# A change to a kernel

A Trainium2 kernel in raw Bass. Each change is traced through the code before it is run; then its result is given, and at the end why.

## The inputs

From the reference program:

~~~python
kernel_name = 'mk_flamingo_gated_d4_seqx_r8_8ae23c'
~~~

The reference program's inputs, by name, type and shape:

~~~text
x: float32 [128, 64, 128]
ctx_1024: float32 [128, 64, 128]
mask_BxS_ik0: int32 [128, 64]
mask_Bx1xSxS2_ik1: int32 [128, 1, 64, 64]
mask_BxS2_ik1: int32 [128, 64]
g_xattn: float32 [4]
g_ffn: float32 [4]
L0_xattn_igate_w: float32 [8, 384]
L0_xattn_igate_b: float32 [8]
L0_xattn_fgate_w: float32 [8, 384]
L0_xattn_fgate_b: float32 [8]
L0_xattn_norm_w: float32 [128]
L0_ffn_w1_w: float32 [512, 128]
L0_ffn_w1_s: float32 [512]
L0_ffn_w2_w: float32 [512, 128]
L0_ffn_w2_s: float32 [512]
L0_ffn_h1_w: float32 [512, 512]
L0_ffn_h1_s: float32 [512]
L0_ffn_h2_w: float32 [512, 512]
L0_ffn_h2_s: float32 [512]
L0_ffn_w3_w: float32 [128, 512]
L0_ffn_w3_s: float32 [128]
L1_xattn_wq: float32 [128, 128]
L1_xattn_bq: float32 [128]
L1_xattn_wk: float32 [128, 128]
L1_xattn_bk: float32 [128]
L1_xattn_wv: float32 [128, 128]
L1_xattn_bv: float32 [128]
L1_xattn_wo: float32 [128, 128]
L1_xattn_bo: float32 [128]
L1_ffn_w_gate: float32 [384, 128]
L1_ffn_w_up: float32 [384, 128]
L1_ffn_w_down: float32 [128, 384]
L2_xattn_W_out: float32 [128, 128]
L2_xattn_b_out: float32 [128]
L2_ffn_Wg: float32 [8, 128, 128]
L2_ffn_Wu: float32 [8, 128, 128]
L2_ffn_Wd: float32 [8, 128, 128]
L2_ffn_Wr: float32 [128, 8]
L2_ffn_temperature: float32 [1]
L3_xattn_Wq_w: float32 [128, 128]
L3_xattn_Wq_b: float32 [128]
L3_xattn_Wk_w: float32 [128, 128]
L3_xattn_Wk_b: float32 [128]
L3_ffn_wqkv: float32 [2, 128, 1536]
L3_ffn_q_scale: float32 [2, 64]
L3_ffn_k_scale: float32 [2, 64]
L3_ffn_wo: float32 [2, 512, 128]
L3_ffn_ln_g: float32 [2, 128]
L3_ffn_ln_b: float32 [2, 128]
L3_ffn_w1: float32 [2, 128, 682]
L3_ffn_b1: float32 [2, 682]
L3_ffn_w2: float32 [2, 341, 128]
L3_ffn_b2: float32 [2, 128]
~~~

## The kernel

This version passes the check below. Parts that the changes do not touch are left out, as marked.

~~~python
from contextlib import ExitStack
import numpy as np
import concourse.bass as bass
from concourse import mybir
F32 = mybir.dt.float32
BF16 = mybir.dt.bfloat16
I32 = mybir.dt.int32
I16 = mybir.dt.int16
ALU = mybir.AluOpType
ACT = mybir.ActivationFunctionType
AX = mybir.AxisListType.X
P = 128
S = 64
NB = 128
NT = NB * S // P
PAIRS = NT // 2
CH = 512
# ... lines 18 to 22 left out
def past(n):
    return n + 1
class Stage:
# ... lines 26 to 34 left out
    def sb(self, name, shape, dt=F32):
        return self.stack.enter_context(self.nc.sbuf_tensor(f"{self.name}_{name}", list(shape), dt))
    def two(self, name, shape, dt=F32):
        return [self.sb(f"{name}{j}", shape, dt) for j in range(2)]
    def sem(self, name):
        self.sems.append(self.nc.alloc_semaphore(f"{self.name}_{name}"))
        return self.sems[-1]
    def counter(self, name, start=1):
        sem = self.sem(name)
# ... lines 44 to 47 left out
def at(it, j, lag, work, pairs=PAIRS):
    pair, j = it + (j + lag) // 2, (j + lag) % 2
    if not isinstance(pair, int) or 0 <= pair < pairs:
        work(pair, j)
def steps(eng, step, pairs=PAIRS):
    for it in (-1, 0):
# ... lines 54 to 58 left out
    for it in (pairs - 1, pairs):
# ... lines 60 to 119 left out
def normed(dve, m, dst, t, src=None):
    src = m.X if src is None else src
    return dve.tensor_scalar(dst, src[:, t, :], m.mean[:, bass.ds(t, 1)], m.rstd[:, bass.ds(t, 1)],
                             ALU.subtract, ALU.mult)
def per_head(ap, h, w):
    return ap.rearrange("p (h w) -> p h w", h=h, w=w)
def spread_heads(ap, w):
    return ap[:, :, None].broadcast_to([ap.shape[0], ap.shape[1], w])
def repeat_heads(ap, h):
    return ap[:, None, :].broadcast_to([ap.shape[0], h, ap.shape[1]])
def gated_memory(nc, m, d):
    H, W = 8, 16
    KW = H * S
    with Stage(nc, "gates") as st:
        wq, wk, wv = st.sb("wq", [P, 2 * H]), st.sb("wk", [P, 2 * H]), st.sb("wv", [P, 2 * H])
# ... lines 135 to 222 left out
    with Stage(nc, "memory") as st:
        xn, qT, ctxT = st.two("xn", [P, P]), st.two("qT", [P, P]), st.two("ctxT", [P, P])
# ... lines 225 to 227 left out
        vd = st.two("vd", [P, 2, H // 2, 2, W + 1])
        dmat, cT = st.two("dmat", [P, H, S]), st.two("cT", [P, H // 2, P])
        top, low, den = st.two("top", [P, H]), st.two("low", [P, H]), st.two("den", [P, H])
# ... lines 231 to 235 left out
        ones_set = st.sem("ones_set")
# ... lines 237 to 279 left out
                    dve.tensor_reduce(top[j][:], z, AX, ALU.max).then_inc(e["max_done"][j], 1)
# ... lines 281 to 414 left out
                    dve.tensor_tensor(xs, xs, out[j][:], ALU.add).then_inc(n["added"][j], 1)
# ... lines 416 to 453 left out
        last = normed(dve, m, dst[:, t], first + t)
    return last
def feature_major(nc, m, name, dst, router=None, prefetch=()):
# ... lines 457 to 528 left out
        last = dve.bn_stats(m.S6[:, first + k, :], m.X[:, first + k, :])
    return last
def l0_ffn(nc, m, d, own):
    F = 4
    xnT = own.enter_context(nc.sbuf_tensor("l0f_xnT", [P, NT, P], F32))
# ... lines 534 to 541 left out
    with Stage(nc, "l0f") as st:
# ... lines 543 to 546 left out
        down, scaled_y, added = st.sem2("down"), st.sem2("scaled_y"), st.sem2("added")
# ... lines 548 to 610 left out
def l2_ffn(nc, m, d, own):
    E = 8
    LOWER, UPPER, CENTER = 0.5 - float(np.log(4.0 / 3.0)), 0.5, 1.0 / float(np.e)
    xnT = own.enter_context(nc.sbuf_tensor("l2f_xnT", [P, NT, P], F32))
# ... lines 615 to 684 left out
    with Stage(nc, "l2f") as st:
        gate, hid = st.two("gate", [P, 2, CH]), st.two("hid", [P, 2, CH])
        up, silued, hidden, down = (st.sem2(n) for n in ("up", "silued", "hidden", "down"))
        added = [st.counter(f"added{j}", TPC + 1) for j in range(2)]
# ... lines 689 to 691 left out
        with nc.Block() as block:
# ... lines 693 to 704 left out
            def _(pe):
                def expand(it, e, j):
                    x = xnT[:, bass.ds(it * 8 + 4 * j, TPC), :]
                    pe.wait_ge(added[j], used(it * E + e - 1))
# ... lines 709 to 734 left out
            def _(dve):
# ... lines 736 to 739 left out
                def add(it, e, j):
                    dve.wait_ge(down[j], past(it * E + e + 1))
                    dve.wait_ge(added[j], used(it * E + e))
                    for t in range(TPC):
                        tile = it * 8 + 4 * j + t
                        dve.scalar_tensor_tensor(m.X[:, tile, :], bank(j, e, 0)[:, t * P:t * P + P],
                                                 mix[:, tile, e:e + 1], m.X[:, tile, :],
                                                 ALU.mult, ALU.add).then_inc(added[j], 1)
                def measure(it, j):
                    dve.wait_ge(added[j], used(it * E + E))
# ... lines 750 to 765 left out
def attention16(nc, m, d, name, projected, gate_at):
    H, W = 16, 8
    E = H // 2
    G = E // 2
    n_pair = 2 * (W + 1)
    with Stage(nc, name) as st:
        wo, bo = st.sb("wo", [P, P]), st.sb("bo", [1, P])
        loads = [(wo[:], d[f"{name}_wo"]), (bo[:], d[f"{name}_bo"])]
        if projected:
            wq, wk, wv = st.sb("wq", [P, P]), st.sb("wk", [P, P]), st.sb("wv", [P, P])
# ... lines 776 to 781 left out
            xnT, kT = st.two("xnT", [P, P]), st.two("kT", [P, P])
# ... lines 783 to 790 left out
        vd = st.two("vd", [P, 2, E, 2, W + 1])
        prob, pT = st.two("prob", [P, H, S]), st.two("pT", [P, 2 * G, P])
        top, inv = st.two("top", [P, H]), st.two("inv", [P, H])
        o, oT = st.two("o", [P, P]), st.two("oT", [P, P])
        loaded, masked, ones_set = st.sem("loaded"), st.sem("masked"), st.sem("ones_set")
# ... lines 796 to 801 left out
        A, G0, F = [x[:] for x in m.A], [x[:, 0:CH] for x in m.B], [x[:, CH:2 * CH] for x in m.B]
        k_in = kT if projected else ctxT
        n_masked = 5 if projected else 3
        with nc.Block() as block:
            @block.sync
            def _(sp):
                for tile, src in loads:
                    sp.dma_start(tile, src).then_inc(loaded, 16)
# ... lines 810 to 819 left out
            def _(pool):
                for j in range(2):
                    for b in range(2):
                        pool.tensor_copy(vd[j][:, b, :, :, W], repeat_heads(m.half[:], E)).then_inc(ones_set, 1)
                with pool.Fori(0, PAIRS) as it:
                    for j in range(2):
# ... lines 826 to 829 left out
                        pool.wait_ge(scored[j], past(it))
# ... lines 831 to 843 left out
            def _(dve):
# ... lines 845 to 847 left out
                def keep_v(it, j):
                    dve.wait_ge(q_set[j], past(it + 1))
                    dve.wait_ge(mixed[j], past(it))
                    v = F[j][:, 2 * P:4 * P].rearrange("p (b g u w) -> p b g u w", b=2, g=E, u=2)
                    b_v = bv[:].rearrange("p (g u w) -> p g u w", g=E, u=2)
                    for u in range(2):
                        r = slice(u * S, u * S + S)
                        last = dve.tensor_tensor(vd[j][r, :, :, u, 0:W], v[r, :, :, u],
                                                 b_v[r, None, :, u].broadcast_to([S, 2, E, W]), ALU.add)
                    last.then_inc(values[j], 1)
                def shift(it, j):
                    s = per_head(A[j], H, S)
                    dve.wait_ge(scored[j], past(it + 1))
                    dve.tensor_reduce(top[j][:], s, AX, ALU.max).then_inc(max_done[j], 1)
                    dve.wait_ge(max_done[j], past(it + 1))
# ... lines 863 to 865 left out
                def outputs(it, j):
                    out = G0[j][:, 0:H * (W + 1)].rearrange("p (h w) -> p h w", h=H)
                    dve.wait_ge(mixed[j], past(it + 1))
                    dve.reciprocal(inv[j][:], out[:, :, W]).then_inc(inverted[j], 1)
                    dve.wait_ge(inverted[j], past(it + 1))
# ... lines 871 to 873 left out
                def update(it, j):
                    t = it * 2 + j
                    dve.wait_ge(out_done[j], past(it + 1))
                    dve.scalar_tensor_tensor(m.X[:, t, :], G0[j][:, P:2 * P],
                                             m.tanh_g[:, gate_at:gate_at + 1], m.X[:, t, :],
                                             ALU.mult, ALU.add).then_inc(added[j], 1)
                    dve.wait_ge(added[j], past(it + 1))
                    dve.bn_stats(m.S6[:, t, :], m.X[:, t, :])
                for j in range(2):
                    if projected:
                        dve.memset(vd[j][:, :, :, :, 0:W], 0.0).then_inc(masked, 1)
# ... lines 885 to 892 left out
                dve.wait_ge(ones_set, 4)
# ... lines 894 to 902 left out
            def _(act):
# ... lines 904 to 908 left out
                def copy_x(it, j):
                    act.wait_ge(turned[j], past(it + 1))
                    if projected:
                        act.wait_ge(proj[j], past(it))
                        act.copy(xnT[j][:], F[j][:, 0:P]).then_inc(copied[j], 1)
                    else:
                        act.wait_ge(scored[j], past(it))
                        keep_q(j, lambda dst, src, u: act.copy(dst, src)).then_inc(q_set[j], 1)
                def set_k(it, j):
                    act.wait_ge(turned[j], past(it + 1))
                    act.wait_ge(spread[j], past(it))
                    act.activation(kT[j][:], F[j][:, P:2 * P], ACT.Identity, bias=bk[:]).then_inc(k_set[j], 1)
                def set_q(it, j):
                    act.wait_ge(proj[j], past(it + 1))
                    act.wait_ge(scored[j], past(it))
# ... lines 924 to 934 left out
                def copy_p(it, j):
                    act.wait_ge(p_turned[j], past(it + 1))
                    act.wait_ge(mixed[j], past(it))
                    act.copy(pT[j][:], A[j].rearrange("p (g q) -> p g q", g=2 * G)).then_inc(p_copied[j], 1)
                def copy_o(it, j):
                    act.wait_ge(o_turned[j], past(it + 1))
                    act.wait_ge(out_done[j], past(it))
                    act.copy(oT[j][:], G0[j][:, 0:P]).then_inc(o_copied[j], 1)
# ... lines 943 to 955 left out
            def _(pe):
                def turn_x(it, j):
# ... lines 958 to 968 left out
                    pe.transpose(F[j][:, 0:P], xn[j][:], m.ident[:]).then_inc(turned[j], 1)
# ... lines 970 to 973 left out
                def scores(it, j):
                    pe.wait_ge(p_copied[j], past(it))
# ... lines 976 to 984 left out
                    last.then_inc(scored[j], 1)
# ... lines 986 to 991 left out
                def mix(it, j):
                    pe.wait_ge(p_copied[j], past(it + 1))
                    pe.wait_ge(values[j], past(it + 1))
                    pe.wait_ge(added[j], past(it))
# ... lines 996 to 1004 left out
                def turn_o(it, j):
                    pe.wait_ge(o_done[j], past(it + 1))
                    pe.transpose(G0[j][:, 0:P], o[j][:], m.ident[:]).then_inc(o_turned[j], 1)
                def project_o(it, j):
                    pe.wait_ge(o_copied[j], past(it + 1))
# ... lines 1010 to 1014 left out
                pe.wait_ge(ones_set, 4)
# ... lines 1016 to 1029 left out
def l3_xattn(nc, m, d, own):
    with Stage(nc, "l3x") as st:
# ... lines 1032 to 1035 left out
        xn, xnT, qT, kT = (st.two(n, [P, P]) for n in ("xn", "xnT", "qT", "kT"))
# ... lines 1037 to 1039 left out
        prob, pT = st.two("prob", [P, P]), st.two("pT", [P, P])
        top, total, inv = (st.two(n, [P, 1]) for n in ("top", "total", "inv"))
        loaded, masked, zeroed = st.sem("loaded"), st.sem("masked"), st.sem("zeroed")
        arrived = st.counter("arrived")
        (ctx_in, normed_x, turned, copied, proj, q_set, scored, times, plus, max_done, exped,
         p_turned, p_copied, mixed, inverted, gated, added) = (
            st.sem2(n) for n in ("ctx_in", "normed_x", "turned", "copied", "proj", "q_set", "scored",
                                 "times", "plus", "max_done", "exped", "p_turned", "p_copied", "mixed",
                                 "inverted", "gated", "added"))
        with nc.Block() as block:
            @block.sync
            def _(sp):
                for tile, src in loads:
                    sp.dma_start(tile[:], d[src]).then_inc(loaded, 16)
                parts = 8
                tiles = NT // parts
                with sp.Fori(0, parts) as part:
# ... lines 1057 to 1062 left out
                    for j in range(2):
                        sp.sem_inc(ctx_in[j], tiles // 2)
            @block.vector
            def _(dve):
# ... lines 1067 to 1069 left out
                def weigh(it, j):
                    t = it * 2 + j
                    dve.wait_ge(scored[j], past(it + 1))
                    dve.wait_ge(exped[j], past(it))
                    dve.tensor_tensor(score[j][:], m.B[j][:, 0:S], factor[:, t, :], ALU.mult).then_inc(times[j], 1)
# ... lines 1075 to 1077 left out
                    dve.tensor_reduce(top[j][:], score[j][:], AX, ALU.max, negate=True).then_inc(max_done[j], 1)
                def invert(it, j):
                    dve.wait_ge(exped[j], past(it + 1))
                    dve.reciprocal(inv[j][:], total[j][:]).then_inc(inverted[j], 1)
                    dve.wait_ge(inverted[j], past(it + 1))
                    dve.tensor_scalar(inv[j][:], inv[j][:], m.tanh_g[:, 3:4], None, ALU.mult).then_inc(gated[j], 1)
                def update(it, j):
# ... lines 1085 to 1087 left out
                    dve.scalar_tensor_tensor(m.X[:, t, :], m.B[j][:, 2 * P:3 * P], inv[j][:], m.X[:, t, :],
                                             ALU.mult, ALU.add).then_inc(added[j], 1)
                def measure(it, j):
                    dve.wait_ge(added[j], past(it + 1))
                    dve.bn_stats(m.S6[:, it * 2 + j, :], m.X[:, it * 2 + j, :])
                for j in range(2):
                    dve.memset(prob[j][:], 0.0).then_inc(zeroed, 1)
# ... lines 1095 to 1106 left out
            def _(act):
                def copy_x(it, j):
                    act.wait_ge(turned[j], past(it + 1))
                    act.wait_ge(proj[j], past(it))
                    act.copy(xnT[j][:], m.A[j][:, 0:P]).then_inc(copied[j], 1)
                def set_qk(it, j):
                    act.wait_ge(proj[j], past(it + 1))
                    act.wait_ge(scored[j], past(it))
                    act.activation(kT[j][:], m.A[j][:, P:2 * P], ACT.Identity, bias=bk[:])
                    act.activation(qT[j][:], m.A[j][:, 2 * P:3 * P], ACT.Identity, bias=bq[:]).then_inc(q_set[j], 1)
                def exps(it, j):
                    act.wait_ge(max_done[j], past(it + 1))
                    act.wait_ge(inverted[j], past(it))
# ... lines 1120 to 1125 left out
                def copy_p(it, j):
                    act.wait_ge(p_turned[j], past(it + 1))
                    act.wait_ge(mixed[j], past(it))
                    act.copy(pT[j][:], m.B[j][:, CH:CH + P]).then_inc(p_copied[j], 1)
# ... lines 1130 to 1138 left out
            def _(pe):
                def turn_x(it, j):
                    pe.wait_ge(normed_x[j], past(it + 1))
                    pe.wait_ge(q_set[j], past(it))
                    pe.transpose(m.A[j][:, 0:P], xn[j][:], m.ident[:]).then_inc(turned[j], 1)
# ... lines 1144 to 1148 left out
                def scores(it, j):
                    pe.wait_ge(q_set[j], past(it + 1))
                    pe.wait_ge(added[j], past(it))
# ... lines 1152 to 1154 left out
                    last.then_inc(scored[j], 1)
                def turn_p(it, j):
                    pe.wait_ge(exped[j], past(it + 1))
                    pe.transpose(m.B[j][:, CH:CH + P], prob[j][:], m.ident[:]).then_inc(p_turned[j], 1)
                def mix(it, j):
                    pe.wait_ge(p_copied[j], past(it + 1))
# ... lines 1161 to 1171 left out
def quantizer(nc, m, name, maxima, scale, inverse):
    with Stage(nc, name) as st:
        own, all_ = st.sb("own", [P, 1]), st.sb("all", [P, 1])
        own_max, all_max, step = st.sem("own_max"), st.sem("all_max"), st.sem("step")
        with nc.Block() as block:
            @block.vector
            def _(dve):
                dve.tensor_reduce(own[:], maxima, AX, ALU.max).then_inc(own_max, 1)
# ... lines 1180 to 1187 left out
def l1_ffn(nc, m, d, own):
    F = 3
    BLOCK = 32
    NBL = 3 * F * P // BLOCK
# ... lines 1192 to 1201 left out
    with Stage(nc, "l1f_w") as st:
        w, q = st.sb("w", [P, 3 * F * P]), st.sb("q", [P, 3 * F * P])
        big, inv = st.sb("big", [P, NBL]), st.sb("inv", [P, NBL])
        loaded, step, turned, ready = st.sem("loaded"), st.sem("step"), st.sem("turned"), st.sem("ready")
        with nc.Block() as block:
# ... lines 1207 to 1210 left out
            def _(dve):
                blocks = lambda x: x[:].rearrange("p (n k) -> p n k", k=BLOCK)
# ... lines 1213 to 1226 left out
                dve.tensor_tensor(blocks(q), blocks(q), spread_heads(big[:], BLOCK), ALU.mult).then_inc(ready, 1)
# ... lines 1228 to 1237 left out
    with Stage(nc, "l1f_xmax") as st:
        ends = st.sb("ends", [P, 2, NT])
        found = st.sem("found")
        spread_mean = m.mean[:, None, :].broadcast_to([P, 2, NT])
        spread_rstd = m.rstd[:, None, :].broadcast_to([P, 2, NT])
        with nc.Block() as block:
            @block.vector
            def _(dve):
                dve.tensor_reduce(ends[:, 0], m.X[:], AX, ALU.max)
                dve.tensor_reduce(ends[:, 1], m.X[:], AX, ALU.min).then_inc(found, 1)
# ... lines 1248 to 1253 left out
    with Stage(nc, "l1f_x") as st:
# ... lines 1255 to 1258 left out
        with nc.Block() as block:
# ... lines 1260 to 1283 left out
            def _(act):
# ... lines 1285 to 1288 left out
                def copy_x(it, j):
                    act.wait_ge(turned[j], past(it + 1))
                    act.copy(xT[:, bass.ds(it * 8 + 4 * j, TPC), :], bank[j]).then_inc(copied[j], 1)
# ... lines 1292 to 1336 left out
    with Stage(nc, "l1f_ug") as st:
# ... lines 1338 to 1342 left out
        with nc.Block() as block:
# ... lines 1344 to 1370 left out
            def _(dve):
                def keep(c, o, rounded_in, src, dst, kept):
                    dve.wait_ge(rounded_in, done(c, o))
                    dve.tensor_scalar(tokens(dst, o, c), src[:, o], -ROUND, 32767.0, ALU.add, ALU.min).then_inc(kept, 1)
# ... lines 1375 to 1386 left out
                def find(c, o):
                    dve.wait_ge(times[o], past(c + 1))
                    dve.tensor_reduce(maxima[:, 0, bass.ds(c * F + o, 1)], h[:, o], AX, ALU.max,
# ... lines 1390 to 1408 left out
    def small(name, *ops):
        with Stage(nc, name) as st:
            step = st.sem("step")
            with nc.Block() as block:
                @block.vector
                def _(dve):
                    for n, op in enumerate(ops):
# ... lines 1416 to 1424 left out
    with Stage(nc, "l1f_h") as st:
        sig, h, hr, prod = (st.sb(n, [P, F, CH]) for n in ("sig", "h", "hr", "prod"))
# ... lines 1427 to 1429 left out
        with nc.Block() as block:
# ... lines 1431 to 1446 left out
            def _(dve):
# ... lines 1448 to 1466 left out
                def find(c, o):
                    dve.wait_ge(product, done(c, o))
                    dve.tensor_reduce(maxima[:, 0, bass.ds(c * F + o, 1)], prod[:, o], AX, ALU.max,
# ... lines 1470 to 1489 left out
    with Stage(nc, "l1f_down") as st:
        prod, oq = st.two("prod", [P, F, CH]), st.two("oq", [P, F, CH])
        multiplied, rounded, quantized, down, added = (
            st.sem2(n) for n in ("multiplied", "rounded", "quantized", "down", "added"))
        with nc.Block() as block:
            @block.vector
            def _(dve):
# ... lines 1497 to 1505 left out
                def update(it, j):
                    xs = m.X[:, bass.ds(it * 8 + 4 * j, TPC), :]
                    dve.wait_ge(down[j], past(it + 1))
                    dve.scalar_tensor_tensor(xs, banks[j][0].rearrange("p (t w) -> p t w", t=TPC), m.tanh_g[:, 5:6], xs,
                                             ALU.mult, ALU.add).then_inc(added[j], 1)
                    dve.wait_ge(added[j], past(it + 1))
# ... lines 1512 to 1530 left out
            def _(pe):
                def contract(it, j):
                    pe.wait_ge(quantized[j], past(it + 1))
                    pe.wait_ge(added[j], past(it))
# ... lines 1535 to 1537 left out
                                             wT[:, 2 * F + o], start=(o == 0), stop=(o == F - 1))
                    last.then_inc(down[j], 1)
                def step(it, j):
                    at(it, j, 0, contract, CHUNK_PAIRS)
                steps(pe, step, CHUNK_PAIRS)
HEADS3, W3 = 8, 64
INNER = HEADS3 * W3
HID3 = int(P * 4 * 2 / 3)
PARTS3 = [(n, min(P, HID3 - n)) for n in range(0, HID3, P)]
def local_attention(nc, m, d, y, layer):
    G = HEADS3 // 2
    with Stage(nc, f"la{layer}") as st:
        wq, wk, wv = (st.sb(n, [P, INNER]) for n in ("wq", "wk", "wv"))
        wo = st.sb("wo", [P, G, P])
        cos, sin = st.sb("cos", [P, 2, W3]), st.sb("sin", [P, 2, W3])
        by, by_swapped = st.sb("by", [P, 2, W3]), st.sb("by_swapped", [P, 2, W3])
        half_power = st.sb("half_power", [P, 2 * HEADS3])
# ... lines 1555 to 1589 stand in the diff
                for tile, src in loads:
                    sp.dma_start(tile[:], src).then_inc(loaded, 16)
            @block.scalar
            def _(act):
                def copy_y(it, j):
                    act.wait_ge(y_turned[j], past(it))
                    act.copy(ys[j][:], y[:, it * 2 + j, :]).then_inc(y_copied[j], 1)
# ... lines 1597 to 1606 stand in the diff
                    act.activation(sq[j][:, 0], F0[j], ACT.Square)
                    act.activation(sq[j][:, 1], F1[j], ACT.Square).then_inc(squared[j], 1)
# ... lines 1609 to 1633 stand in the diff
                    at(it, j, -1, copy_p)
                    at(it, j, 2, copy_h)
                    at(it, j, 0, exps)
                    at(it, j, 2, squares)
                    at(it, j, 1, values)
                    at(it, j, -1, copy_o)
                steps(act, step)
            @block.vector
            def _(dve):
                def lengths(it, j):
                    dve.wait_ge(squared[j], past(it + 1))
                    dve.wait_ge(rooted[j], past(it))
                    dve.tensor_reduce(length[j][:], sq[j][:].rearrange("p n (h w) -> p (n h) w", h=HEADS3), AX,
                                      ALU.add).then_inc(summed[j], 1)
                    dve.wait_ge(summed[j], past(it + 1))
                    dve.tensor_scalar(length[j][:], length[j][:], 1e-24, None, ALU.max).then_inc(floored[j], 1)
                def normalize(it, j):
                    dve.wait_ge(rooted[j], past(it + 1))
                    dve.wait_ge(qk_turned[j], past(it))
                    for n, src in enumerate((F0[j], F1[j])):
                        last = dve.tensor_tensor(per_head(qk[j][:, n], HEADS3, W3), per_head(src, HEADS3, W3),
                                                 spread_heads(rlen[j][:, n * HEADS3:(n + 1) * HEADS3], W3), ALU.mult)
                    last.then_inc(scaled[j], 1)
                def cosines(it, j):
                    dve.wait_ge(scaled[j], past(it + 1))
                    dve.wait_ge(rotated[j], past(it))
                    heads = lambda x: x.rearrange("p n (h w) -> p n h w", h=HEADS3)
# ... lines 1661 to 1705 stand in the diff
                    at(it, j, -1, outputs)
                    at(it, j, 2, lengths)
                    at(it, j, -2, add)
# ... lines 1709 to 1717 stand in the diff
                    for j in range(2):
                        pool.wait_ge(floored[j], past(it + 1))
                        pool.wait_ge(scaled[j], past(it))
                        pool.tensor_tensor(rlen[j][:], length[j][:], half_power[:], ALU.pow).then_inc(rooted[j], 1)
                        x = qk[j][:].rearrange("p n (h w) -> p n h w", h=HEADS3)
                        z = sq[j][:].rearrange("p n (h w) -> p n h w", h=HEADS3)
                        along = lambda w: sin[:, :, None, w].broadcast_to([P, 2, HEADS3, w.stop - w.start])
                        lo, hi = slice(0, W3 // 2), slice(W3 // 2, W3)
                        pool.wait_ge(scaled[j], past(it + 1))
                        pool.tensor_tensor(z[:, :, :, lo], x[:, :, :, hi], along(lo), ALU.mult)
                        pool.tensor_tensor(z[:, :, :, hi], x[:, :, :, lo], along(hi), ALU.mult).then_inc(sined[j], 1)
                        pool.wait_ge(sined[j], past(it + 1))
                        pool.wait_ge(cosed[j], past(it + 1))
                        pool.tensor_tensor(qk[j][:], turned[j][:], sq[j][:], ALU.add).then_inc(rotated[j], 1)
            @block.tensor
            def _(pe):
                def turn_y(it, j):
                    pe.wait_ge(y_copied[j], past(it + 1))
                    pe.wait_ge(q_copied[j], past(it))
                    pe.matmul(F0[j][0:S, 0:P], ys[j][:, 0:P // 2], m.ident[:], start=True, stop=True)
                    pe.matmul(F0[j][S:P, 0:P], ys[j][:, P // 2:P], m.shift[:], start=True, stop=True)\
# ... lines 1739 to 1753 stand in the diff
                    pe.wait_ge(v_kept[j], past(it + 1))
                    for n, dst in enumerate((F0[j], F1[j])):
                        for g in range(G):
# ... lines 1757 to 1789 stand in the diff
                    for g in range(G):
                        last = pe.transpose(G0[j][:, g * P:g * P + P], o[j][:, g * P:g * P + P], m.ident[:])
                    last.then_inc(o_turned[j], 1)
                def project(it, j):
                    pe.wait_ge(o_copied[j], past(it + 1))
                    for g in range(G):
# ... lines 1796 to 1802 stand in the diff
                    at(it, j, -2, project)
                    at(it, j, 2, turn_y)
                    at(it, j, 0, scores)
                    at(it, j, 2, make_qk)
                    at(it, j, -1, mix)
                    at(it, j, 1, make_v)
                    at(it, j, -1, turn_o)
                steps(pe, step)
def gated_gelu(nc, m, d, y, layer):
    with Stage(nc, f"gg{layer}") as st:
        F = len(PARTS3)
        w1, w2 = st.sb("w1", [P, 2 * HID3]), st.sb("w2", [P, F, P])
        b1, b2 = st.sb("b1", [P, 2, F]), st.sb("b2", [1, P])
        lg, lb = st.sb("lg", [P, 1]), st.sb("lb", [P, 1])
        loads = [(w1, "l3f_w1"), (w2, "l3f_w2"), (b1, "l3f_b1"), (b2, "l3f_b2"), (lg, "l3f_lg"), (lb, "l3f_lb")]
        half_power = st.sb("half_power", [P, TPC])
        h, hT = st.two("h", [P, TPC, P]), st.two("hT", [P, CH])
        stats = st.two("stats", [P, TPC, 6])
        mean, delta, var, rstd = (st.two(n, [P, TPC]) for n in ("mean", "delta", "var", "rstd"))
        gate, hid = st.two("gate", [P, F, CH]), st.two("hid", [P, F, CH])
        loaded, ready = st.sem("loaded"), st.sem("ready")
        (moved, h_set, stat, parts, terms, aggregated, rooted, normed_h, turned, copied, up, gelued, hidden, down, added) = (
            st.sem2(n) for n in ("moved", "h_set", "stat", "parts", "terms", "aggregated", "rooted", "normed_h", "turned",
                                 "copied", "up", "gelued", "hidden", "down", "added"))
        A0, A1 = [x[:, 0:CH] for x in m.A], [x[:, CH:2 * CH] for x in m.A]
        B0, B1 = [x[:, 0:CH] for x in m.B], [x[:, CH:2 * CH] for x in m.B]
        up_bank = lambda j, o: (A0, A1)[o % 2][j]
        gate_bank = lambda j, o: (B0, B1)[o % 2][j]
        with nc.Block() as block:
            @block.sync
            def _(sp):
                for tile, src in loads:
                    sp.dma_start(tile[:], d[src][layer]).then_inc(loaded, 16)
            @block.vector
            def _(dve):
# ... lines 1838 to 1874 left out
                def add(it, j):
                    dve.wait_ge(down[j], past(it + 1))
                    ty = y[:, bass.ds(it * 8 + 4 * j, TPC), :]
                    dve.tensor_tensor(ty, ty, A1[j].rearrange("p (t w) -> p t w", t=TPC), ALU.add)\
                       .then_inc(added[j], 1)
# ... lines 1880 to 1898 left out
            def _(act):
                def copy_h(it, j):
                    act.wait_ge(turned[j], past(it + 1))
                    act.wait_ge(hidden[j], past(it * F))
                    act.activation(hT[j][:], B0[j], ACT.Identity, scale=lg[:], bias=lb[:]).then_inc(copied[j], 1)
                def gelus(it, j):
                    for o, (_, k) in enumerate(PARTS3):
# ... lines 1906 to 1914 left out
            def _(pe):
# ... lines 1916 to 1919 left out
                def turn(it, j):
                    pe.wait_ge(normed_h[j], past(it + 1))
                    for t in range(TPC):
                        last = pe.transpose(B0[j][:, t * P:t * P + P], h[j][:, t], m.ident[:])
                    last.then_inc(turned[j], 1)
                def expand(it, j):
                    pe.wait_ge(copied[j], past(it + 1))
                    pe.wait_ge(added[j], past(it))
                    for o, (n, k) in enumerate(PARTS3):
                        if o >= 2:
                            pe.wait_ge(hidden[j], past(it * F + o - 1))
                        pe.matmul(up_bank(j, o)[0:k], w1[:, n:n + k], hT[j][:], start=True, stop=True)
                        pe.matmul(gate_bank(j, o)[0:k], w1[:, HID3 + n:HID3 + n + k], hT[j][:],
                                  start=True, stop=True).then_inc(up[j], 1)
                def contract(it, j):
                    pe.wait_ge(hidden[j], past(it * F + F))
                    for t in range(TPC):
                        dst = A1[j][:, t * P:t * P + P]
                        pe.matmul(dst, m.ones_row[:], b2[:], start=True, stop=False)
                        for o, (_, k) in enumerate(PARTS3):
                            last = pe.matmul(dst, hid[j][0:k, o, t * P:t * P + P], w2[0:k, o],
# ... lines 1941 to 1949 left out
def l3_ffn(nc, m, d, own):
# ... lines 1951 to 1961 left out
    with Stage(nc, "l3f_out") as st:
        with nc.Block() as block:
            @block.vector
            def _(dve):
                with dve.Fori(0, NCH) as it:
                    for xs, ys in ((m.X[:, bass.ds(it * TPC, TPC), :], y[:, bass.ds(it * TPC, TPC), :]),):
                        dve.scalar_tensor_tensor(xs, ys, m.tanh_g[:, 7:8], xs, ALU.mult, ALU.add)
class Memory:
    def __init__(self, nc, ctx):
        def sb(name, shape, dt=F32):
            return ctx.enter_context(nc.sbuf_tensor(name, list(shape), dt))
# ... lines 1973 to 1975 left out
        self.ident, self.ident_bf = sb("ident", [P, P]), sb("ident_bf", [P, P], BF16)
# ... lines 1977 to 1980 left out
        self.causal, self.causal_bf = sb("causal", [P, S]), sb("causal_bf", [P, S], BF16)
        self.half = sb("half", [P, 2])
# ... lines 1983 to 1986 left out
        self.A = [ctx.enter_context(nc.psum_tensor(f"A{j}", [P, 1024], F32)) for j in range(2)]
        self.B = [ctx.enter_context(nc.psum_tensor(f"B{j}", [P, 1024], F32)) for j in range(2)]
def store(nc, m, d):
    with Stage(nc, "store") as st:
        stored = st.sem("stored")
# ... lines 1992 to 2028 left out
def rotary_tables():
    f = np.float32
    half = np.arange(0, W3, 2, dtype=f)
# ... lines 2032 to 2039 left out
    both = lambda t: np.ascontiguousarray(np.tile(np.stack([t * scale, t / scale], axis=1), (2, 1, 1)).astype(f))
# ... lines 2041 to 2058 left out
def more_layout(d, v, rows, T):
# ... lines 2060 to 2078 left out
    keys = np.broadcast_to(v["mask_BxS2_ik1"].reshape(NT, 2, 1, S), (NT, 2, S, S))
# ... lines 2080 to 2116 left out
~~~

## The check

Each version is built for the chip and then run in the instruction-level simulator with its race detector on. The run must end, and the outputs must be finite and agree with the reference within bounds. A version can fail by a data race, a semaphore race, a deadlock, NaN or inf, wrong values, a read of memory that it has not written, or a refusal by the build. The simulator fills memory that was never written with NaN and refuses most reads of bytes that still belong to an earlier tile.

## Change 1, to the kernel above

~~~diff
--- before.py
+++ after.py
@@ -1555,35 +1555,31 @@
         loads = [(wq, d["l3f_wq"][layer]), (wk, d["l3f_wk"][layer]), (wv, d["l3f_wv"][layer]),
                  (wo, d["l3f_wo"][layer]), (cos, d["c_cos"]), (sin, d["c_sin"]), (by, d["l3f_scale"][layer]),
                  (by_swapped, d["l3f_scale_swapped"][layer])]
-        ys, hT, hT2 = st.two("ys", [P, P]), st.two("hT", [P, P]), st.two("hT2", [P, 2, 2, S])
+        ys, hT = st.two("ys", [P, P]), st.two("hT", [P, P])
         sq, qk, turned = (st.two(n, [P, 2, INNER]) for n in ("sq", "qk", "turned"))
         length, rlen = st.two("length", [P, 2 * HEADS3]), st.two("rlen", [P, 2 * HEADS3])
         qT = st.two("qT", [P, G, P])
-        kd = st.two("kd", [P, G, 2, 2, S])
-        vd = st.two("vd", [P, 2, G, 2, W3 + 1])
-        prob, pT = st.two("prob", [P, HEADS3, S]), st.two("pT", [P, G, P])
+        kT = st.two("kT", [P, G, P])
+        vd = st.two("vd", [P, 2, G, W3 + 1])
+        prob, pT = st.two("prob", [P, G, 2, S]), st.two("pT", [P, G, P])
         top, inv = st.two("top", [P, HEADS3]), st.two("inv", [P, HEADS3])
         o, oT = st.two("o", [P, INNER]), st.two("oT", [P, G, P])
         loaded, ready, ones_set = st.sem("loaded"), st.sem("ready"), st.sem("ones_set")
         (y_copied, y_turned, h_copied, qk_made, squared, summed, floored, rooted, scaled, v_made, v_kept,
-         cosed, sined, rotated, qk_turned, q_copied, k_kept_low, k_kept_high, scored, max_done,
+         cosed, sined, rotated, qk_turned, q_copied, k_copied, scored, max_done,
          shifted, exped, p_turned, p_copied, mixed, inverted, o_done, o_turned, o_copied, out_done, added) = (
             st.sem2(n) for n in ("y_copied", "y_turned", "h_copied", "qk_made", "squared", "summed", "floored",
                                  "rooted", "scaled", "v_made", "v_kept", "cosed", "sined",
-                                 "rotated", "qk_turned", "q_copied", "k_kept_low", "k_kept_high", "scored",
+                                 "rotated", "qk_turned", "q_copied", "k_copied", "scored",
                                  "max_done", "shifted", "exped", "p_turned", "p_copied", "mixed", "inverted",
                                  "o_done", "o_turned", "o_copied", "out_done", "added"))
         F0, F1 = [x[:, 0:CH] for x in m.A], [x[:, CH:2 * CH] for x in m.A]
         G0, G1 = [x[:, 0:CH] for x in m.B], [x[:, CH:2 * CH] for x in m.B]
         blocks = lambda x: x.rearrange("p (g q) -> p g q", g=G)
-        def keep_v(eng_copy, j, u):
-            r = slice(u * S, u * S + S)
-            for b, src in enumerate((F0[j], F1[j])):
-                last = eng_copy(vd[j][r, b, :, u, 0:W3], src.rearrange("p (g u w) -> p g u w", g=G, u=2)[r, :, u])
-            return last
-        def keep_k(eng_copy, j, u):
-            r = slice(u * S, u * S + S)
-            return eng_copy(kd[j][r, :, :, u], F1[j].rearrange("p (g b k) -> p g b k", g=G, b=2)[r])
+        both = [x[:].rearrange("p (u c) -> p u c", u=2) for x in m.B]
+        sim = [x[:, :, 0:G * S].rearrange("p u (g k) -> p u g k", g=G) for x in both]
+        half = [x[:, :, G * S:CH] for x in both]
+        out = [x[:, :, 0:G * (W3 + 1)].rearrange("p u (g w) -> p u g w", g=G) for x in both]
         with nc.Block() as block:
             @block.sync
             def _(sp):
@@ -1597,10 +1593,7 @@
                 def copy_h(it, j):
                     act.wait_ge(y_turned[j], past(it + 1))
                     act.wait_ge(v_made[j], past(it))
-                    act.copy(hT[j][:], F0[j][:, 0:P])
-                    for b in range(2):
-                        last = act.copy(hT2[j][:, b], repeat_heads(F0[j][:, b * S:b * S + S], 2))
-                    last.then_inc(h_copied[j], 1)
+                    act.copy(hT[j][:], F0[j][:, 0:P]).then_inc(h_copied[j], 1)
                 def squares(it, j):
                     act.wait_ge(qk_made[j], past(it + 1))
                     act.wait_ge(rotated[j], past(it))
@@ -1609,25 +1602,25 @@
                 def values(it, j):
                     act.wait_ge(v_made[j], past(it + 1))
                     act.wait_ge(mixed[j], past(it))
-                    keep_v(act.copy, j, 0)
-                    keep_v(act.copy, j, 1).then_inc(v_kept[j], 1)
+                    act.copy(vd[j][:, :, :, 0:W3], F0[j].rearrange("p (b g w) -> p b g w", b=2, g=G))\
+                       .then_inc(v_kept[j], 1)
                 def copy_qk(it, j):
                     act.wait_ge(qk_turned[j], past(it + 1))
                     act.wait_ge(scored[j], past(it))
                     act.copy(qT[j][:], blocks(F0[j])).then_inc(q_copied[j], 1)
-                    keep_k(act.copy, j, 1).then_inc(k_kept_high[j], 1)
+                    act.copy(kT[j][:], blocks(F1[j])).then_inc(k_copied[j], 1)
                 def exps(it, j):
                     act.wait_ge(shifted[j], past(it + 1))
                     act.activation(prob[j][:], prob[j][:], ACT.Exp, scale=8.0).then_inc(exped[j], 1)
                 def copy_p(it, j):
                     act.wait_ge(p_turned[j], past(it + 1))
                     act.wait_ge(mixed[j], past(it))
-                    act.copy(pT[j][:], blocks(G1[j])).then_inc(p_copied[j], 1)
+                    act.copy(pT[j][:].rearrange("p (n g) q -> p n (g q)", n=2), half[j]).then_inc(p_copied[j], 1)
                 def copy_o(it, j):
                     act.wait_ge(o_turned[j], past(it + 1))
                     act.wait_ge(out_done[j], past(it))
                     act.copy(oT[j][:], blocks(G0[j])).then_inc(o_copied[j], 1)
-                act.wait_ge(ones_set, 8)
+                act.wait_ge(ones_set, 2)
                 def step(it, j):
                     at(it, j, 2, copy_y)
                     at(it, j, 0, copy_qk)
@@ -1661,45 +1654,38 @@
                     dve.tensor_tensor(heads(turned[j][:]), heads(qk[j][:]),
                                       cos[:, :, None, :].broadcast_to([P, 2, HEADS3, W3]), ALU.mult)\
                        .then_inc(cosed[j], 1)
-                def keys(it, j):
-                    dve.wait_ge(qk_turned[j], past(it + 1))
-                    dve.wait_ge(scored[j], past(it))
-                    keep_k(dve.tensor_copy, j, 0).then_inc(k_kept_low[j], 1)
                 def shift(it, j):
                     dve.wait_ge(scored[j], past(it + 1))
-                    dve.tensor_reduce(top[j][:], per_head(G0[j], HEADS3, S), AX, ALU.max).then_inc(max_done[j], 1)
+                    dve.tensor_reduce(top[j][:].rearrange("p (u g) -> p u g", u=2), sim[j], AX, ALU.max)\
+                       .then_inc(max_done[j], 1)
                     dve.wait_ge(max_done[j], past(it + 1))
                     dve.wait_ge(p_turned[j], past(it))
-                    dve.tensor_tensor(prob[j][:], per_head(G0[j], HEADS3, S), spread_heads(top[j][:], S),
+                    tops = top[j][:].rearrange("p (u g) -> p u g", u=2)[:, :, :, None].broadcast_to([P, 2, G, S])
+                    dve.tensor_tensor(prob[j][:].rearrange("p g u k -> p u g k"), sim[j], tops,
                                       ALU.subtract).then_inc(shifted[j], 1)
                 def outputs(it, j):
-                    outs = [[x[j][:, 0:4 * (W3 + 1)].rearrange("p (h w) -> p h w", h=4) for x in (G0, G1)]
-                        for j in range(2)]
                     dve.wait_ge(mixed[j], past(it + 1))
-                    for n in range(2):
-                        last = dve.reciprocal(inv[j][:, 4 * n:4 * n + 4], outs[j][n][:, :, W3])
-                    last.then_inc(inverted[j], 1)
+                    dve.reciprocal(inv[j][:].rearrange("p (u g) -> p u g", u=2), out[j][:, :, :, W3])\
+                       .then_inc(inverted[j], 1)
                     dve.wait_ge(inverted[j], past(it + 1))
                     dve.wait_ge(o_turned[j], past(it))
-                    for n in range(2):
-                        last = dve.tensor_tensor(per_head(o[j][:], HEADS3, W3)[:, 4 * n:4 * n + 4],
-                                                 outs[j][n][:, :, 0:W3],
-                                                 spread_heads(inv[j][:, 4 * n:4 * n + 4], W3), ALU.mult)
+                    for u in range(2):
+                        last = dve.tensor_tensor(o[j][:].rearrange("p (g u w) -> p g u w", g=G, u=2)[:, :, u],
+                                                 out[j][:, u, :, 0:W3],
+                                                 spread_heads(inv[j][:, u * G:u * G + G], W3), ALU.mult)
                     last.then_inc(o_done[j], 1)
                 def add(it, j):
                     t = it * 2 + j
                     dve.wait_ge(out_done[j], past(it + 1))
                     dve.tensor_tensor(y[:, t, :], y[:, t, :], G1[j][:, 0:P], ALU.add).then_inc(added[j], 1)
                 for j in range(2):
-                    dve.memset(kd[j][:], 0.0).then_inc(ones_set, 1)
-                    dve.memset(vd[j][:, :, :, :, 0:W3], 0.0).then_inc(ones_set, 1)
+                    dve.memset(vd[j][:, :, :, W3:W3 + 1], 1.0).then_inc(ones_set, 1)
                 dve.wait_ge(loaded, 16 * len(loads))
                 dve.tensor_tensor(cos[:], cos[:], by[:], ALU.mult).then_inc(ready, 1)
                 dve.tensor_tensor(sin[:], sin[:], by_swapped[:], ALU.mult).then_inc(ready, 1)
-                dve.wait_ge(ones_set, 8)
+                dve.wait_ge(ones_set, 2)
                 dve.wait_ge(ready, 3)
                 def step(it, j):
-                    at(it, j, 0, keys)
                     at(it, j, 1, normalize)
                     at(it, j, 0, shift)
                     at(it, j, 1, cosines)
@@ -1709,9 +1695,6 @@
                 steps(dve, step)
             @block.gpsimd
             def _(pool):
-                for j in range(2):
-                    for b in range(2):
-                        pool.tensor_copy(vd[j][:, b, :, :, W3], repeat_heads(m.half[:], G)).then_inc(ones_set, 1)
                 pool.memset(half_power[:], -0.5).then_inc(ready, 1)
                 pool.wait_ge(ready, 3)
                 with pool.Fori(0, PAIRS) as it:
@@ -1739,15 +1722,17 @@
                       .then_inc(y_turned[j], 1)
                 def make_qk(it, j):
                     pe.wait_ge(h_copied[j], past(it + 1))
-                    pe.wait_ge(k_kept_low[j], past(it))
-                    pe.wait_ge(k_kept_high[j], past(it))
+                    pe.wait_ge(k_copied[j], past(it))
                     pe.matmul(F0[j], hT[j][:], wq[:], start=True, stop=True)
                     pe.matmul(F1[j], hT[j][:], wk[:], start=True, stop=True).then_inc(qk_made[j], 1)
                 def make_v(it, j):
                     pe.wait_ge(scaled[j], past(it + 1))
-                    for b, dst in enumerate((F0[j], F1[j])):
-                        last = pe.matmul(dst, hT2[j][:, b].rearrange("p u k -> p (u k)"), wv[:],
-                                         start=True, stop=True)
+                    for b in range(2):
+                        for u in range(2):
+                            last = pe.matmul(F0[j][u * S:u * S + S, b * G * W3:(b + 1) * G * W3],
+                                             hT[j][:, b * S:b * S + S],
+                                             wv[:].rearrange("p (g u w) -> p g u w", g=G, u=2)[:, :, u],
+                                             start=True, stop=True)
                     last.then_inc(v_made[j], 1)
                 def turn_qk(it, j):
                     pe.wait_ge(rotated[j], past(it + 1))
@@ -1757,33 +1742,33 @@
                             last = pe.transpose(dst[:, g * P:g * P + P], qk[j][:, n, g * P:g * P + P], m.ident[:])
                     last.then_inc(qk_turned[j], 1)
                 def scores(it, j):
-                    pe.wait_ge(o_copied[j], past(it))
-                    pe.matmul(G0[j], m.ident_bf[:], repeat_heads(m.causal_bf[:], HEADS3), start=True, stop=False)
+                    pe.wait_ge(added[j], past(it))
+                    for u in range(2):
+                        pe.matmul(both[j][:, u, 0:G * S], m.ident_bf[:], repeat_heads(m.causal_bf[:], G),
+                                  start=True, stop=False)
                     pe.wait_ge(q_copied[j], past(it + 1))
-                    pe.wait_ge(k_kept_low[j], past(it + 1))
-                    pe.wait_ge(k_kept_high[j], past(it + 1))
-                    for b in range(2):
-                        for g in range(G):
-                            last = pe.matmul(G0[j][b * S:b * S + S, g * P:g * P + P], qT[j][:, g, b * S:b * S + S],
-                                             kd[j][:, g, b].rearrange("p u k -> p (u k)"), start=False,
-                                             stop=(g == G - 1))
+                    pe.wait_ge(k_copied[j], past(it + 1))
+                    for g in range(G):
+                        for b in range(2):
+                            for u in range(2):
+                                r = slice(u * S, u * S + S)
+                                last = pe.matmul(sim[j][b * S:b * S + S, u, g], qT[j][r, g, b * S:b * S + S],
+                                                 kT[j][r, g, b * S:b * S + S], start=False, stop=(g == G - 1))
                     last.then_inc(scored[j], 1)
                 def turn_p(it, j):
                     pe.wait_ge(exped[j], past(it + 1))
-                    pe.wait_ge(added[j], past(it))
-                    p = prob[j][:].rearrange("p h k -> p (h k)")
                     for g in range(G):
-                        last = pe.transpose(G1[j][:, g * P:g * P + P], p[:, g * P:g * P + P], m.ident[:])
+                        last = pe.transpose(half[j][:, g // 2, g % 2 * P:g % 2 * P + P],
+                                            prob[j][:, g].rearrange("p u k -> p (u k)"), m.ident[:])
                     last.then_inc(p_turned[j], 1)
                 def mix(it, j):
                     pe.wait_ge(p_copied[j], past(it + 1))
-                    n = 2 * (W3 + 1)
-                    for b in range(2):
-                        for g in range(G):
-                            dst = (G0, G1)[g // 2][j]
-                            last = pe.matmul(dst[b * S:b * S + S, g % 2 * n:g % 2 * n + n],
-                                             pT[j][:, g, b * S:b * S + S],
-                                             vd[j][:, b, g].rearrange("p u w -> p (u w)"), start=True, stop=True)
+                    for g in range(G):
+                        for b in range(2):
+                            for u in range(2):
+                                r = slice(u * S, u * S + S)
+                                last = pe.matmul(out[j][b * S:b * S + S, u, g], pT[j][r, g, b * S:b * S + S],
+                                                 vd[j][r, b, g], start=True, stop=True)
                     last.then_inc(mixed[j], 1)
                 def turn_o(it, j):
                     pe.wait_ge(o_done[j], past(it + 1))
@@ -1796,7 +1781,7 @@
                         last = pe.matmul(G1[j][:, 0:P], oT[j][:, g], wo[:, g], start=(g == 0), stop=(g == G - 1))
                     last.then_inc(out_done[j], 1)
                 pe.wait_ge(loaded, 16 * len(loads))
-                pe.wait_ge(ones_set, 8)
+                pe.wait_ge(ones_set, 2)
                 def step(it, j):
                     at(it, j, 0, turn_qk)
                     at(it, j, -1, turn_p)
~~~

### Trace

1. Hunks in order.
 - Buffers: `hT2` and `kd` go. `kT [P,G,P]` arrives, `vd` becomes `[P,2,G,65]`, and `prob` becomes `[P,G,2,S]`.
 - Semaphores: `k_kept_low` and `k_kept_high` become `k_copied`.
 - Views over `m.B[j]`: `both`, `sim` (columns 0:256 of each bank), `half` (256:512) and `out` (0:260).
 - Act: `copy_h` is one copy, `values` is one copy from `F0`, `copy_qk` writes `kT`, `copy_p` reads `half`, and the `ones_set` wait is 2.
 - DVE: `keys` goes; `shift` and `outputs` use the new views; one memset per j; the `ones_set` wait is 2.
 - Pool: the `vd` ones copies go.
 - PE: `make_qk` waits `k_copied`. `make_v` issues four matmuls into `F0`. `scores` waits `added` instead of `o_copied` and uses 64-row tiles. `turn_p` loses its `added` wait. `mix` uses 64-row tiles.

2. Does `vd` hold written bytes before `mix`? `dve.memset(vd[j][:, :, :, W3:W3 + 1], 1.0)` writes column 64 for both j, giving 2 increments of `ones_set`; act, DVE and PE wait for 2. Columns 0:64 come from `values`, with `F0` viewed as (b g w) = 2·4·64 = 512. `make_v` with b, u writes partitions u·64 to u·64+63 and columns b·256 to b·256+255, so all 128×512 are covered. Entry (u·64+k, b, g, w) is the value of head (g,u) for key k of half b, which is what `mix` wants with `r` chosen by u. Closed.

3. Do new matmul operands break a tile rule? In `scores`, `qT[j][r, g, ...]` and `kT[j][r, g, ...]` both start at partition 0 or 64, and the output starts at b·64. The Trainium skill, PSUM page, says that different row tiles may not write one bank at the same time. Here u=0 rows 0:64 write bank 0 of `m.B[j]`, while u=1 rows 64:128 write bank 1. `mix` follows the same split through `out[j][..., u, g]`. The two row tiles never share a bank.

4. Are the accumulation bits right? `pe.matmul(both[j][:, u, 0:G * S], ..., start=True, stop=False)` opens each bank over all four quadrants and columns 0:256. Every score matmul is `start=False` on those columns. No other start falls in those banks between them: PE issues in order and only waits in between. Score plus mask is formed once per element.

5. Does `out`, 4·65 = 260 columns, clobber `half`, which begins at 256? Columns 256 to 259 overlap. `mix` waits `p_copied[j] >= past(it + 1)`, and `copy_p` has read `half` by then. The next `turn_p` follows `exped`, which follows `shifted` and `scored`, and `scores` follows `added` of the previous pair. That chain puts all reads of `out` before the rewrite, so the overlap is harmless.

6. Who protects `F0` and `F1`? `make_qk` waits `k_copied` of the previous pair. Act issues the `qT` copy before the `kT` copy in a strict FIFO, and `turn_y`, ahead of `make_qk`, waits `q_copied` explicitly. `scores` waits both `q_copied` and `k_copied` at `past(it + 1)`. No gap appears here.

7. Layouts. `top` viewed as (u g) receives a [P,2,4] maximum. `prob` is written through `p g u k -> p u g k`, so `prob[:, g]` is (u k) and contiguous for the transpose. `half[j][:, g // 2, g % 2 * P...]` places g=0,1 in bank 0 and g=2,3 in bank 1, and `copy_p` with n=2 restores that order. `o` is written at (g u w). Values agree.

8. The moved wait: `scores` now begins with `pe.wait_ge(added[j], past(it))`. `past(n)` is n+1, and `counter(..., start=1)` shows the base of 1, so `past(it)` means that `it` adds have finished. Pair 0: the wait is for 1 and passes. Pair 1: the wait is for 2, so `add(0, j)` must finish before `scores(1, j)`. Can DVE reach that add?

9. The DVE step order, from the diff and the printed lines after it, is: `at(it, j, 1, normalize)`, `at(it, j, 0, shift)`, `at(it, j, 1, cosines)`, `at(it, j, -1, outputs)`, `at(it, j, 2, lengths)`, `at(it, j, -2, add)`. With `pair, j = it + (j + lag) // 2, (j + lag) % 2`, lag 0 keeps (it, j). Lag -2 gives j=0: -2//2 = -1, remainder 0; j=1: -1//2 = -1, remainder 1. Both are (it-1, j). So step (1,0) issues `shift(1,0)` and only later `add(0,0)`.

10. Run by hand.
 - Step (0,0): `shift(0,0)` waits `scored[0] >= 2`, which `scores(0,0)` supplies. `add(-1,0)` is outside the range and does nothing.
 - Step (0,1): the same for j=1; `outputs` at lag -1 is pair 0, j=0. `add(-1,1)` is skipped.
 - Step (1,0) on PE: `project(0,0)` at lag -2 runs and raises `out_done[0]` to 2. Then `scores(1,0)` waits `added[0] >= 2`; the value is 1.
 - Step (1,0) on DVE: `shift(1,0)` does `dve.wait_ge(scored[j], past(it + 1))`, that is `scored[0] >= 3`; the value is 2.
 The only increment of `added[0]` to 2 is in `add(0,0)`, behind `shift(1,0)` in the DVE stream. The only increment of `scored[0]` to 3 is in `scores(1,0)`, behind the PE wait.

11. Could something break that cycle? The body of `steps` is left out, but it calls the same `step` on each engine, and the order inside one step is fixed by the printed lines. Step (1,0) contains both `shift(1,0)` and `add(0,0)`, whichever loop form issues it. No other engine increments `added` inside the block. In the old code `scores` waited only for `o_copied` before its mask matmul, and the `added` wait sat in `turn_p` at lag -1: `turn_p(1,0)` is issued in step (1,1), after DVE has passed `add(0,0)` in step (1,0). The cycle therefore comes with this change.

12. A middle trip, it = 10, would need `add(9,0)` behind `shift(10,0)` in the same way, but the run never gets there. The first stop is pair 1, j=0, of the first `local_attention` call.

13. Weighing: steps 2 to 7 close on data, layout, banks and tile rules. The loop of steps 8 to 11 is certain on every schedule, since DVE and PE each sit at a wait that the other must release. No access before it looks unordered or unwritten. The forecast is a deadlock at `scores(1,0)` against `shift(1,0)`.

Verdict before the run: it deadlocks (chance of passing: 3 in 100).

### Result

The version deadlocked.

~~~text
DeadlockException: Deadlock detected!
simulate(): machine quiescent with 12 timeline(s) still parked — deadlock:
  Core 0: PE waits for DVE, DVE waits for PE.
  The program has branches, so an instruction said to be still to come may never run.
  Core 0: PE is stuck at I-9902 (Matmult, kernel.py:1747): la0_added0 (Sem161) is 1 and must be >= 2. DVE I-9604 (TensorTensor, kernel.py:1680) would add 1, but comes 14 instructions after I-9583, where DVE is stuck; 2 more instructions would add to it.
  Core 0: DVE is stuck at I-9583 (TensorReduce, kernel.py:1659): la0_scored0 (Sem137) is 2 and must be >= 3. PE I-9921 (Matmult, kernel.py:1755) would add 1, but comes 18 instructions after I-9902, where PE is stuck; 1 more instruction would add to it.
  Core 0: ACT is stuck at I-9425 (Activation, kernel.py:1614): la0_shifted0 (Sem141) is 2 and must be >= 3. DVE I-9586 (TensorTensor, kernel.py:1664) would add 1, but comes 2 instructions after I-
~~~

## Trying a fix

Steps 8 to 11 found this: PE in `scores` needs `la0_added0` at 2 and sees 1, while DVE in `shift` needs `la0_scored0` at 3 and sees 2. `sim` now covers the `G1` columns that `add` reads, so the wait must stay; `add` must be issued before `shift`.

~~~diff
--- before.py
+++ after.py
@@ -1688,9 +1688,9 @@
                 def step(it, j):
                     at(it, j, 1, normalize)
+                    at(it, j, -2, add)
                     at(it, j, 0, shift)
                     at(it, j, 1, cosines)
                     at(it, j, -1, outputs)
                     at(it, j, 2, lengths)
-                    at(it, j, -2, add)
                 steps(dve, step)
             @block.gpsimd
~~~

In step (1,0) PE issues `project(0,0)` before `scores(1,0)`, so `add(0,0)` can finish and release `scores`, which then releases `shift(1,0)`. The inputs of `project` come from `outputs`, `turn_o` and `copy_o` of the step before, so the earlier `add` closes no new cycle. The order holds in every later step. The remaining risk is a data or semaphore race in the new tile layout, which the first stop hid; the printed waits appear to cover it. Chance of passing: 88 in 100.

The patched version passed the check.

The pass confirms that `add` placed ahead of `shift` breaks the cycle, and it did not show the race feared in the forecast; the patched version was not run on a chip. The patch cures the fault and keeps the whole change. It adds no order between `add` and `shift` that the code did not already require, since `scores` waits for that add and `shift` waits for `scores`. The try's statement that the order holds in every later step rests on the left-out body of `steps`; the pass agrees with it. The head of the DVE step, ahead of `normalize`, would break the cycle too; that place was not tested.

## Why change 1 failed

In the passing kernel the `added` wait stood in `turn_p` at lag -1, so for pair 1, j=0 it came in step (1,1), after DVE's `add(0,0)` of step (1,0). `scores` waited only for `o_copied` before its mask matmul.

The rule comes from the code: each engine's stream runs in program order and a wait blocks what follows. A chip would hang too; the Trainium skill's page on debugging hangs lists unsatisfiable semaphore waits as a cause. The chip case is not run.

The trace in hindsight. Steps 8 to 10 decided it: the moved wait, the DVE order and the hand run of step (1,0). They hold. Step 8 took the base of 1 for the `sem2` semaphores from the default of `counter`, and step 11 relied on the body of `steps`; both rest on left-out lines. The message confirms the base and the place of the stop. The first run stopped at pair 1, before any output was compared, so it did not test the values behind the tile and layout closures of steps 2 to 7; the patched version keeps those views and operands, and it passed.

To carry over. When a wait is moved to an earlier stage of a software-pipelined loop, find its producer's place in the other engine's step order and check that nothing ahead of that producer waits, directly or through another engine, on the stage now being held or on what follows it in its stream.
